# A change to a kernel

A Trainium2 kernel in Tile. Each change is traced through the code before it is run; then its result is given, and at the end why.

## The inputs

From the reference program:

~~~python
kernel_name = 'mk_xattn_ffn_d1_seqx_r2_5da952'
~~~

The reference program's inputs, by name, type and shape:

~~~text
x: float32 [16, 512, 512]
ctx_2048: float32 [16, 512, 1024]
mask_BxS2_if0: int32 [16, 512]
L0_xattn_W_in: float32 [512, 512]
L0_xattn_b_in: float32 [512]
L0_xattn_g_res: float32 [512]
L0_xattn_g_init: float32 [1024]
L0_ffn_W_r: float32 [512, 512]
L0_ffn_W_k: float32 [512, 512]
L0_ffn_W_v: float32 [512, 512]
L0_ffn_mu_r: float32 [512]
L0_ffn_mu_k: float32 [512]
~~~

## The kernel

This version passes the check below.

~~~python
import heapq
import math
from contextlib import ExitStack
import numpy as np
import concourse.bass as bass
import concourse.tile as tile
from concourse import mybir
from concourse._compat import with_exitstack
F32 = mybir.dt.float32
F32R = mybir.dt.float32r
F16 = mybir.dt.float16
BF16 = mybir.dt.bfloat16
I32 = mybir.dt.int32
AF = mybir.ActivationFunctionType
ALU = mybir.AluOpType
PSUM = bass.MemoryType.PSUM
DRAM = bass.MemoryType.DRAM
P = 128
T = 512
D = 512
DG = 1024
NJ = 4
NC = 4
J = range(NJ)
EPSILON = 0.001
BCOEF = float(np.exp(np.float32(-EPSILON)))
ADEC = -math.expm1(-EPSILON)
PE, DVE, ACT, POOL, SP = "tensor", "vector", "scalar", "gpsimd", "sync"
ENGINES = (PE, DVE, ACT, POOL, SP)
INF = 1e9
HOP = 0.2
TINY = 4.0
FLEX = 12.0
BACKLOG = 1.5
DMA = {"hw": (0.5, 1.2, 2.0), "sw": (1.4, 1.2, 4.0)}
class Piece:
    def __init__(self, n, engines, fn, reads, writes, new, due, moves, early, at, port, lead):
        self.n, self.engines, self.fn, self.new, self.port = n, engines, fn, new, port
        self.names = {k[0] for k in reads} | {k[0] for k in writes} | set(new)
        self.due, self.moves, self.early, self.at, self.lead = due, moves, early, at, lead
        self.queue = "sw" if engines[0][0] == POOL else "hw"
        self.before, self.after = set(), set()
        self.late, self.ready, self.done = due, 0.0, False
    def span(self):
        s = min(c for _, c in self.engines)
        return self.lead + s + (sum(DMA[self.queue]) + self.moves if self.moves else HOP)
class Plan:
    def __init__(self, slots):
        self.slots = slots
        self.pieces, self.writer, self.readers = [], {}, {}
    def add(self, engines, fn, reads=(), writes=(), new=None, due=INF, moves=0.0, early=INF, at=None, port=(), lead=0.0):
        p = Piece(len(self.pieces), engines, fn, reads, writes, new or {}, due, moves, early, at, port, lead)
        for k in reads:
            if k in self.writer:
                p.before.add(self.writer[k])
            self.readers.setdefault(k, []).append(p.n)
        for k in writes:
            if k in self.writer:
                p.before.add(self.writer[k])
            p.before.update(self.readers.pop(k, ()))
            self.writer[k] = p.n
        p.before.discard(p.n)
        for q in p.before:
            self.pieces[q].after.add(p.n)
        self.pieces.append(p)
    def deadlines(self):
        ps = self.pieces
        users, home = {}, {}
        for p in ps:
            for k in p.names:
                users.setdefault(k, []).append(p)
            home.update({k: p for k in p.new})
        for _ in range(3):
            for p in reversed(ps):
                for a in p.after:
                    p.late = min(p.late, ps[a].late - p.span())
            for kind, n in self.slots.items():
                ks = sorted((k for k in home if home[k].new[k][0] == kind), key=lambda k: home[k].late)
                for k, k2 in zip(ks, ks[n:]):
                    for p in users[k]:
                        p.late = min(p.late, home[k2].late - p.span())
        for p in ps:
            if p.at is not None:
                p.late = p.at
            elif p.engines[0][0] == PE and p.due < INF:
                p.late = max(p.late, p.due - EASE)
        self.left = {k: len(u) for k, u in users.items()}
        self.turn = {kind: sorted((p.late, p.n) for p in ps for v in p.new.values() if v[0] == kind)
                     for kind in self.slots}
    def order(self):
        self.deadlines()
        ps = self.pieces
        free = {k: list(range(n)) for k, n in self.slots.items()}
        held, idle = {}, {e: 1.3 if e == PE else 1.0 for e in ENGINES}
        queue = {e: [] for e in ENGINES}
        wait = [len(p.before) for p in ps]
        events, out = [], []
        dma = {"hw": 1.6, "sw": 0.0}
        port = {DVE: 0.0, POOL: 0.0}
        def offer(p):
            for e, _ in p.engines:
                heapq.heappush(queue[e], (p.late - (TINY if p.engines[0][1] < 0.15 else 0.0), p.n))
        for p in ps:
            if not wait[p.n]:
                offer(p)
        now, left = 0.0, len(ps)
        course = sorted((p for p in ps if p.engines[0][0] == PE), key=lambda p: -p.late)
        wake = [1.0, 1.3]
        while left:
            if not wake and not events:
                print("stuck at", now, {k: len(v) for k, v in free.items()}, "left", left)
                print("held", sorted((v, k) for k, v in held.items() if self.left[k]))
                for e in ENGINES:
                    print(e, [(round(l), ps[n].new, sorted(ps[n].names)) for l, n in sorted(queue[e])[:12] if not ps[n].done])
                raise RuntimeError("no piece can start")
            now = min(wake[0] if wake else INF, events[0][0] if events else INF)
            while wake and wake[0] <= now:
                heapq.heappop(wake)
            while events and events[0][0] <= now:
                _, what, n, e = heapq.heappop(events)
                p = ps[n]
                if what == 1:
                    for k in p.names:
                        self.left[k] -= 1
                        if not self.left[k] and k in held:
                            kind, s = held[k]
                            heapq.heappush(free[kind], s)
                else:
                    for a in p.after:
                        if (what == 2) == (ps[a].engines[0][0] == e and not p.moves):
                            wait[a] -= 1
                            if not wait[a]:
                                offer(ps[a])
            for e in ENGINES:
                if idle[e] > now:
                    continue
                while course and course[-1].done:
                    course.pop()
                at = course[-1].late if course else INF
                aside, best = [], None
                while queue[e]:
                    item = heapq.heappop(queue[e])
                    p = ps[item[1]]
                    if p.done:
                        continue
                    slack = item[0] - at
                    cost = dict(p.engines)[e]
                    if slack > p.early or (len(p.engines) > 1 and e == DVE and slack > FLEX):
                        aside.append(item)
                        continue
                    if p.moves and e != POOL and (p.at or 0) > -7 and dma["hw"] > now + BACKLOG:
                        if not any(w > now and w < dma["hw"] - BACKLOG + 0.001 for w in wake):
                            heapq.heappush(wake, dma["hw"] - BACKLOG)
                        aside.append(item)
                        continue
                    take, ok = {}, True
                    for k, kinds in p.new.items():
                        for kind in kinds:
                            used = sum(1 for v in take.values() if v[0] == kind)
                            ahead = 0
                            for l, n in self.turn[kind]:
                                if (l, n) >= (p.late, p.n) or ahead >= len(free[kind]):
                                    break
                                ahead += not ps[n].done
                            if len(free[kind]) > used + ahead:
                                take[k] = (kind, sorted(free[kind])[used])
                                break
                        else:
                            ok = False
                            break
                    if not ok:
                        aside.append(item)
                        continue
                    best = p
                    break
                for item in aside:
                    heapq.heappush(queue[e], item)
                if best is None:
                    continue
                p = best
                for k, v in take.items():
                    free[v[0]].remove(v[1])
                    heapq.heapify(free[v[0]])
                    held[k] = v
                p.done = True
                left -= 1
                cost = dict(p.engines)[e]
                begin = now
                if e in p.port:
                    begin = max(now, port[POOL if e == DVE else DVE])
                    port[e] = begin + cost
                idle[e] = begin + cost
                heapq.heappush(wake, idle[e])
                end = begin + cost
                if p.moves:
                    first, last, _ = DMA[p.queue]
                    t = max(dma[p.queue], end + first)
                    shared = max(0.0, dma["sw" if p.queue == "hw" else "hw"] - t)
                    t += min(2 * p.moves, p.moves + shared / 2)
                    dma[p.queue], end = t, t + last
                heapq.heappush(events, (end, 1, p.n, e))
                heapq.heappush(events, (end, 2, p.n, e))
                heapq.heappush(events, (end if p.moves else end + HOP, 0, p.n, e))
                out.append((now, e, p, take))
        self.end = max(v for v in idle.values())
        return out
class InOrder:
    def __init__(self, tc, engine):
        self._tc, self._engine = tc, engine
    def __getattr__(self, name):
        op = getattr(self._engine, name)
        def issue(*args, **kwargs):
            r = self._tc.keep_in_program_order(op(*args, **kwargs))
            self.last = r
            return r
        return issue
AFTER = mybir.DependencyInfo(mybir.DependencyClass.Sync, mybir.DependencyReason.DATA)
SLOTS = {"x": 3, "raw": 2, "cx": 5, "op": 16, "tmp": 8, "ps": 4, "tr": 4}
SHAPES = {
    "x": [P, NJ, D],
    "raw": [P, 2, T],
    "cx": [P, DG],
    "op": [P, 2, T],
    "tmp": [P, D],
    "ps": [P, D],
    "tr": [P, D],
}
PASS = 0.935
PERIOD = lambda i: (("a", i + 1), ("k", i))
TAT = {0: (0, 1), 2: (2, 3)}
AHEAD = 20.0
EASE = 1.0
NLATE = 3
LEAD = 12.0
LOADS = ["raw1", "x0"]
B_DUE, P_DUE = 10.0, 31.0
START = [("a", 0), ("a", 1), ("t", 0), ("a", 2), ("k", 0)]
T0 = 11.0
ON_ACT = (2, 3, 5, 6, 7, 10, 11)
@with_exitstack
def block_kernel(
    ctx: ExitStack,
    tc: tile.TileContext,
    x: bass.AP,
    xT: bass.AP,
    cx: bass.AP,
    mask: bass.AP,
    winT: bass.AP,
    brow: bass.AP,
    ginit: bass.AP,
    wrT: bass.AP,
    wkT: bass.AP,
    wvT: bass.AP,
    cols_d: bass.AP,
    consts_d: bass.AP,
    tri_d: bass.AP,
    out: bass.AP,
):
    nc = tc.nc
    NB = x.shape[0]
    pe, dve, act, pool, sp = (InOrder(tc, getattr(nc, e)) for e in ENGINES)
    by_name = dict(zip(ENGINES, (pe, dve, act, pool, sp)))
    cpool = ctx.enter_context(tc.tile_pool(name="cpool", bufs=1))
    pools = {
        k: ctx.enter_context(
            tc.tile_pool(name=k, bufs=1, **({"space": PSUM} if k in ("ps", "tr") else {}))
        )
        for k in SLOTS
    }
    spool = ctx.enter_context(tc.tile_pool(name="spool", bufs=3))
    dpool = ctx.enter_context(tc.tile_pool(name="dpool", bufs=4, space=DRAM))
    tri = cpool.tile([P, P], F16, name="tri")
    ones = cpool.tile([P, P], F16, name="ones")
    mean = cpool.tile([P, P], F32, name="mean")
    consts = cpool.tile([P, 3, P], F32, name="consts")
    iota, scan_m, ident = consts[:, 0], consts[:, 1], consts[:, 2]
    bc = cpool.tile([P, 2, D], F32, name="bc")
    g_bc, b_bc = bc[:, 0], bc[:, 1]
    cols = cpool.tile([P, 3, NC], F32, name="cols")
    g_c, mu = cols[:, 0], cols[:, 1:3]
    om = cpool.tile([P, 2, NC], F32, name="om")
    msk = cpool.tile([P, NC, NB], I32, name="msk")
    mhalf = cpool.tile([P, NJ], F32, name="mhalf")
    plug = cpool.tile([P, NB, NJ], I32, name="plug")
    hj = cpool.tile([P, 2, NC, NB], F32, name="hj")
    ohj = cpool.tile([P, NC, NB, NJ], F16, name="ohj")
    wh = {k: cpool.tile([P, NC, D], F32R, name=f"wh{k}") for k in "akrv"}
    wl = {k: cpool.tile([P, NC, D], F32R, name=f"wl{k}") for k in "akrv"}
    junk = cpool.tile([P, DG], BF16, name="junk")
    S = {}
    plan = Plan(SLOTS)
    spec = {}
    def add(engines, fn, r=(), w=(), new=None, **kw):
        if isinstance(engines[0], str):
            engines = (engines,)
        kinds = {}
        for n, v in (new or {}).items():
            kinds[n], spec[n] = v[0], v[1:]
        if engines is HI:
            kw["port"] = (DVE,)
        elif engines is LO:
            kw["port"] = (DVE, POOL)
        elif engines[0][0] == POOL and "moves" not in kw:
            kw["port"] = (POOL,)
        plan.add(engines, fn, r, w, kinds, **kw)
    def K(name, *parts):
        return [(name, p) for p in (parts or (0,))]
    OP = (("op",), [P, 2, T], F32R)
    STAGE = (("op",), [P, 2, D], F32)
    TMP = (("tmp",), [P, D], F32)
    PS = (("ps",), [P, D], F32)
    PST = (("ps", "tr"), [P, D], F32)
    TRP = (("tr", "ps"), [P, D], F32)
    TR = (("tr",), [P, D], F32)
    HI = ((ACT, 0.52), (DVE, 0.34))
    LO = ((DVE, 0.61), (POOL, 1.26))
    def copy(e, o, i):
        (e.tensor_copy if e is dve else e.copy)(o, i)
    def small(eng, cost, fn, r=(), w=(), **kw):
        add((eng, cost), fn, r, w, **kw)
    nc.vector.memset(mhalf, -0.5)
    nc.vector.memset(ones, 1.0)
    nc.vector.memset(mean, 1.0 / D)
    warm = cpool.tile([P, NJ], F32, name="warm")
    hot = S["hot"] = pools["tmp"].tile([P, D], F16, tag="tmp7", name="hot")
    dve.memset(hot, 0.0)
    act.activation(warm, mhalf, AF.Sigmoid)
    wsrc = {
        "a": winT.rearrange("(p cc) e -> p cc e", cc=NC),
        "k": wkT.rearrange("(cc p) e -> p cc e", p=P),
        "r": wrT.rearrange("(cc p) e -> p cc e", p=P),
        "v": wvT.rearrange("(cc p) e -> p cc e", p=P),
    }
    def load_w(k, eng=SP, early=INF, at=None):
        for h in range(2):
            n = f"ws{k}{h}"
            add((eng, 0.5 if eng == SP else 0.1),
                lambda e, n=n, h=h: e.dma_start(S[n], wsrc[k][:, 2 * h : 2 * h + 2]), (), K(n, 0, 1),
                new={n: STAGE}, moves=1.55, early=early, at=at)
    def st(k, c):
        return S[f"ws{k}{c // 2}"][:, c % 2]
    def hi_w(k, c):
        add(HI, lambda e: copy(e, wh[k][:, c], st(k, c)), K(f"ws{k}{c // 2}", c % 2), K(f"wh{k}", c))
    def lo_w(k, c):
        add(LO, lambda e: e.tensor_tensor(wl[k][:, c], st(k, c), wh[k][:, c].bitcast(F32), ALU.subtract),
            K(f"ws{k}{c // 2}", c % 2) + K(f"wh{k}", c), K(f"wl{k}", c))
    W2 = lambda nm, w: (wh, wl)[w][nm]
    QW = ((0, 0), (0, 1), (1, 0))
    def load_raw(b, eng=SP, early=INF, at=None):
        for h in range(2):
            n = f"raw{b}_{h}"
            add((eng, 0.5 if eng == SP else 0.1),
                lambda e, n=n, h=h: e.dma_start(
                    S[n], xT[b].rearrange("(p cc) t -> p cc t", cc=NC)[:, 2 * h : 2 * h + 2]),
                (), K(n), new={n: (("raw",), [P, 2, T], F32)}, moves=1.55, early=early, at=at)
    def load_x(b, eng=SP, early=INF, at=None):
        n = f"x{b}"
        add((eng, 0.5 if eng == SP else 0.1),
            lambda e: e.dma_start(S[n], x[b].rearrange("(p j) d -> p j d", j=NJ)),
            (), K(n, *J), new={n: (("x",), [P, NJ, D], F32)}, moves=3.1, early=early, at=at)
    def load_ctx(b, j, eng=SP, early=INF, at=None):
        n = f"cx{b}_{j}"
        add((eng, 0.5 if eng == SP else 0.1),
            lambda e: e.dma_start(S[n], cx[b].rearrange("(p j) d -> p j d", j=NJ)[:, j]),
            (), K(n), new={n: (("cx",), [P, DG], F32)}, moves=1.55, early=early, at=at)
    def split_x(b, c):
        n, rn = f"xh{b}_{c}", f"raw{b}_{c // 2}"
        add(HI, lambda e: copy(e, S[n][:, 0], S[rn][:, c % 2]), K(rn), K(n, 0), new={n: OP}, early=40)
        add(LO, lambda e: e.tensor_tensor(S[n][:, 1], S[rn][:, c % 2], S[n][:, 0].bitcast(F32), ALU.subtract),
            K(rn) + K(n, 0), K(n, 1))
    def small_tile(n, shape, bufs=3):
        S[n] = spool.tile(shape, F32, tag=n.rstrip("0123456789_"), name=n, bufs=bufs)
        return S[n]
    def stat1(b, j, on_act=False):
        n, s = f"x{b}", f"mv{b}_{j}"
        if on_act:
            def sums(e):
                e.activation(junk[:, :D], S[n][:, j], AF.Copy, accum_out=small_tile(s, [P, 2], 12)[:, 0:1])
            def mean(e):
                e.tensor_scalar(S[s][:, 1:2], S[s][:, 0:1], -1.0 / D, None, ALU.mult)
            def var(e):
                e.activation(junk[:, :D], S[n][:, j], AF.Square, bias=S[s][:, 1:2], accum_out=S[s][:, 0:1])
            add((ACT, 0.65), sums, K(n, j), K(s))
            add((DVE, 0.07), mean, K(s), K(s, 1))
            add((ACT, 0.74), var, K(n, j) + K(s, 1), K(s))
        else:
            def stats(e):
                q = small_tile(f"st{b}_{j}", [P, 6], 4)
                e.bn_stats(q, S[n][:, j])
                e.bn_aggr(small_tile(s, [P, 2], 12), q)
            add((DVE, 0.8), stats, K(n, j), K(s))
    def rs1(b, js):
        def scale(e):
            r = S[f"rs{b}"] if f"rs{b}" in S else small_tile(f"rs{b}", [P, NJ])
            for j in js:
                if 4 * b + j in ON_ACT:
                    e.tensor_scalar(r[:, j : j + 1], S[f"mv{b}_{j}"][:, 0:1], (1.0 + 1e-5) / D, 1e-10,
                                    ALU.mult, ALU.add)
                else:
                    e.tensor_scalar(r[:, j : j + 1], S[f"mv{b}_{j}"][:, 1:2], 1.0 + 1e-5, 1e-10,
                                    ALU.mult, ALU.add)
        js = list(js)
        sl = slice(js[0], js[-1] + 1)
        add((DVE, 0.07 * len(js)), scale, [k for j in js for k in K(f"mv{b}_{j}")], K(f"rs{b}", *js))
        add((POOL, 0.53 if len(js) == 1 else 0.98),
            lambda e: e.tensor_tensor(S[f"rs{b}"][:, sl], S[f"rs{b}"][:, sl], mhalf[:, sl], ALU.pow),
            (), K(f"rs{b}", *js))
    def add_b(b):
        if b == 0:
            for j in J:
                add(LO, lambda e, j=j: e.tensor_tensor(S["x0"][:, j], S["x0"][:, j], b_bc, ALU.add),
                    K("b_bc"), K("x0", j))
        else:
            add((POOL, 1.17),
                lambda e: e.dma_start(S[f"x{b}"], b_bc.unsqueeze(1).broadcast_to([P, NJ, D]), accum_op=ALU.add),
                K("b_bc"), K(f"x{b}", *J), moves=5.8)
    def sq(b, j):
        def fn(e):
            if j == 0:
                small_tile(f"sq{b}", [P, NJ])
            e.activation(junk, S[f"cx{b}_{j}"], AF.Square, accum_out=S[f"sq{b}"][:, j : j + 1])
        add((ACT, 1.07), fn, K(f"cx{b}_{j}") + (K(f"sq{b}", "a") if j else []),
            K(f"sq{b}", j) if j else K(f"sq{b}", 0, "a"), early=40)
    def sq_end(b, js):
        js = list(js)
        sl = slice(js[0], js[-1] + 1)
        k = K(f"sq{b}", *js)
        add((DVE, 0.07), lambda e: e.tensor_scalar(S[f"sq{b}"][:, sl], S[f"sq{b}"][:, sl], 1.0 / DG, 1e-5,
                                                  ALU.mult, ALU.add), (), k)
        add((POOL, 0.53 if len(js) == 1 else 0.98),
            lambda e: e.tensor_tensor(S[f"sq{b}"][:, sl], S[f"sq{b}"][:, sl], mhalf[:, sl], ALU.pow), (), k)
    def scan_u(b, j, one_go=False):
        n = f"cx{b}_{j}"
        u = lambda: S[n][:, :D]
        q = lambda: S[f"sq{b}"][:, j : j + 1]
        if one_go:
            add((DVE, 0.66), lambda e: e.scalar_tensor_tensor(u(), u(), q(), g_bc, ALU.mult, ALU.mult),
                K("g_bc") + K(f"sq{b}", j), K(n), port=(DVE,))
        else:
            add((ACT, 0.61), lambda e: e.activation(u(), u(), AF.Copy, scale=q()), K(f"sq{b}", j), K(n), early=40)
            add((POOL, 1.23), lambda e: e.tensor_tensor(u(), u(), g_bc, ALU.mult), K("g_bc"), K(n))
        if j:
            m = f"cx{b}_{j - 1}"
            add((DVE, 0.6), lambda e: e.scalar_tensor_tensor(u(), S[m][:, :D], ADEC, u(), ALU.mult, ALU.add),
                K(m), K(n), port=(DVE,))
    def scan(b):
        def carry(e):
            e.matmul(S[f"pc{b}"], scan_m, S[f"cx{b}_{NJ - 1}"][:, :D], start=True, stop=True)
        add((PE, PASS), carry, K(f"cx{b}_{NJ - 1}") + K("consts"), K(f"pc{b}"), new={f"pc{b}": PST if b == 0 else PS},
            lead=LEAD if b > 1 else 0.0)
        for j in J:
            n = f"cx{b}_{j}"
            add((DVE, 0.6),
                lambda e, n=n, j=j: e.scalar_tensor_tensor(
                    S[n][:, :D], S[f"pc{b}"], ADEC ** (j + 1), S[n][:, :D], ALU.mult, ALU.add),
                K(f"pc{b}"), K(n))
            def put(e, n=n, j=j):
                if f"dr{b}" not in S:
                    S[f"dr{b}"] = dpool.tile([T, D], F32, tag="dr", name=f"dr{b}")
                e.dma_start(S[f"dr{b}"].rearrange("(p j) d -> p j d", j=NJ)[:, j], S[n][:, :D])
            add((SP, 0.5), put, K(n), K(f"dr{b}", j), moves=0.73)
    def a_mm(b, j, due, kind=PS):
        n = f"pa{b}_{j}"
        sl = slice(j * P, (j + 1) * P)
        for k, (q, w) in enumerate(QW):
            def fn(e, k=k, q=q, w=w):
                for c in range(NC):
                    e.matmul(S[n], S[f"xh{b}_{c}"][:, q, sl], W2("a", w)[:, c],
                             start=(k == 0 and c == 0), stop=(k == 2 and c == NC - 1))
            add((PE, PASS), fn, [y for c in range(NC) for y in K(f"xh{b}_{c}", q) + K("wla" if w else "wha", c)],
                K(n), new={n: kind} if k == 0 else None, due=due + k * PASS, early=AHEAD)
    def a_first():
        ns = [f"pa0_{j}" for j in J]
        for k, (q, w) in enumerate(QW):
            for c in range(NC):
                def fn(e, k=k, q=q, w=w, c=c):
                    for j in J:
                        e.matmul(S[ns[j]], S[f"xh0_{c}"][:, q, j * P : (j + 1) * P], W2("a", w)[:, c],
                                 start=(k == 0 and c == 0), stop=(k == 2 and c == NC - 1))
                add((PE, PASS), fn, K(f"xh0_{c}", q) + K("wla" if w else "wha", c), [K(n)[0] for n in ns],
                    new={n: TRP for n in ns} if k == c == 0 else None, due=due["a", 0, 0] + (4 * k + c) * PASS, early=AHEAD)
    def a_end(b, j):
        n = f"x{b}"
        add((DVE, 0.66),
            lambda e: e.scalar_tensor_tensor(
                S[n][:, j], S[f"pa{b}_{j}"], S[f"rs{b}"][:, j : j + 1], S[n][:, j], ALU.mult, ALU.add),
            K(f"pa{b}_{j}") + K(f"rs{b}", j), K(n, j))
    def gather(b, j):
        add((POOL, 1.04),
            lambda e: e.indirect_dma_start(
                out=S[f"x{b}"][:, j], out_offset=None, in_=S[f"dr{b}"],
                in_offset=bass.IndirectOffsetOnAxis(ap=plug[:, b, j : j + 1], axis=0), compute_op=ALU.add),
            K(f"dr{b}", *J) + K("plug", b), K(f"x{b}", j), moves=2.0)
    def norm2(b, j):
        s = f"r{b}_{j}"
        def stats(e):
            q = small_tile(f"sb{b}_{j}", [P, 6], 4)
            r = small_tile(s, [P, 4], 8)
            e.bn_stats(q, S[f"x{b}"][:, j])
            e.bn_aggr(r[:, 2:4], q)
            e.tensor_scalar(r[:, 0:1], r[:, 3:4], 1e-5, None, ALU.add)
        add((DVE, 1.0), stats, K(f"x{b}", j), K(s))
        add((POOL, 0.53), lambda e: e.tensor_tensor(S[s][:, 0:1], S[s][:, 0:1], mhalf[:, 0:1], ALU.pow), (), K(s))
        add((DVE, 0.07),
            lambda e: e.scalar_tensor_tensor(S[s][:, 1:2], S[s][:, 2:3], -1.0, S[s][:, 0:1], ALU.mult, ALU.mult),
            (), K(s))
        n = f"y{b}_{j}"
        add((ACT, 0.71),
            lambda e: e.activation(S[n], S[f"x{b}"][:, j], AF.Identity, scale=S[s][:, 0:1], bias=S[s][:, 1:2]),
            K(s) + K(f"x{b}", j), K(n), new={n: TMP})
    def transp(b, j, due):
        ns = [f"tr{b}_{c}" for c in range(NC)]
        def fn(e):
            for c in range(NC):
                e.transpose(S[ns[c]][:, j * P : (j + 1) * P], S[f"y{b}_{j}"][:, c * P : (c + 1) * P], ident)
        add((PE, 0.43), fn, K(f"y{b}_{j}") + K("consts") + (K(f"tra{b}") if j else []),
            [y for n in ns for y in K(n, j)] + ([] if j else K(f"tra{b}")),
            new=None if j else {n: TR for n in ns}, due=due)
    def mix(b, w, c, early):
        n, m, pt = f"pv{b}_{w}_{c}", f"m{b}_{w}_{c}", f"tr{b}_{c}"
        def prev(e):
            o = om[:, w, c : c + 1]
            dve.memset(S[n][:, 0:1], 0.0)
            e.activation(S[n][:, P:], S[pt][:, : T - P], AF.Copy, scale=o)
            e.activation(S[n][:, 1:P], S[pt][:, T - P : T - 1], AF.Copy, scale=o)
        add((ACT, 0.73), prev, K(pt, *J) + K("om"), K(n), new={n: TMP}, early=early)
        add((DVE, 0.66),
            lambda e: e.scalar_tensor_tensor(S[n], S[pt], mu[:, w, c : c + 1], S[n], ALU.mult, ALU.add),
            K(pt, *J), K(n))
        add(HI, lambda e: copy(e, S[m][:, 0], S[n]), K(n), K(m, 0), new={m: OP})
        add(LO, lambda e: e.tensor_tensor(S[m][:, 1], S[n], S[m][:, 0].bitcast(F32), ALU.subtract),
            K(n) + K(m, 0), K(m, 1))
    def gemm(n, rk, due, lh, rh):
        for k, (q, w) in enumerate(QW):
            def fn(e, k=k, q=q, w=w):
                for c in range(NC):
                    e.matmul(S[n], lh(c, q, w), rh(c, q, w), start=(k == 0 and c == 0),
                             stop=(k == 2 and c == NC - 1))
            add((PE, PASS), fn, [y for c in range(NC) for y in rk(c, q, w)], K(n),
                new={n: PS} if k == 0 else None, due=due + k * PASS, early=AHEAD)
    def k_first():
        ns = [f"pk0_{d}" for d in range(NC)]
        for k, (q, w) in enumerate(QW):
            for c in range(NC):
                def fn(e, k=k, q=q, w=w, c=c):
                    for d in range(NC):
                        e.matmul(S[ns[d]], W2("k", w)[:, c, d * P : (d + 1) * P], S[f"m0_1_{c}"][:, q],
                                 start=(k == 0 and c == 0), stop=(k == 2 and c == NC - 1))
                add((PE, PASS), fn, K(f"m0_1_{c}", q) + K("wlk" if w else "whk", c), [K(n)[0] for n in ns],
                    new={n: PS for n in ns} if k == c == 0 else None, due=due["k", 0, 0] + (4 * k + c) * PASS, early=AHEAD)
    def k_mm(b, d, due):
        sl = slice(d * P, (d + 1) * P)
        if b:
            gemm(f"pk{b}_{d}", lambda c, q, w: K(f"m{b}_1_{c}", q) + K("wlk" if w else "whk", c), due,
                 lambda c, q, w: W2("k", w)[:, c, sl], lambda c, q, w: S[f"m{b}_1_{c}"][:, q])
        n, p, t = f"kr{b}_{d}", f"pk{b}_{d}", f"ka{b}_{d}"
        add((ACT, 0.48), lambda e: e.activation(S[n], S[p], AF.Relu), K(p), K(n), new={n: TMP})
        add((DVE, 0.6), lambda e: e.scalar_tensor_tensor(S[n], S[p], 0.0, S[n], ALU.max, ALU.mult), K(p), K(n))
        add(HI, lambda e: copy(e, S[t][:, 0], S[n]), K(n), K(t, 0), new={t: OP})
        add(LO, lambda e: e.tensor_tensor(S[t][:, 1], S[n], S[t][:, 0].bitcast(F32), ALU.subtract),
            K(n) + K(t, 0), K(t, 1))
    def r_mm(b, j, due):
        sl = slice(j * P, (j + 1) * P)
        gemm(f"pr{b}_{j}", lambda c, q, w: K(f"m{b}_0_{c}", q) + K("wlr" if w else "whr", c), due,
             lambda c, q, w: S[f"m{b}_0_{c}"][:, q, sl], lambda c, q, w: W2("r", w)[:, c])
        n = f"sg{b}_{j}"
        add((ACT, 0.48), lambda e: e.activation(S[n], S[f"pr{b}_{j}"], AF.Sigmoid), K(f"pr{b}_{j}"), K(n),
            new={n: TMP})
    def v_mm(b, j, due):
        sl = slice(j * P, (j + 1) * P)
        gemm(f"pw{b}_{j}", lambda c, q, w: K(f"ka{b}_{c}", q) + K("wlv" if w else "whv", c), due,
             lambda c, q, w: S[f"ka{b}_{c}"][:, q, sl], lambda c, q, w: W2("v", w)[:, c])
        n = f"sg{b}_{j}"
        add((DVE, 0.6), lambda e: e.tensor_tensor(S[n], S[f"pw{b}_{j}"], S[n], ALU.mult), K(f"pw{b}_{j}"), K(n))
        add(LO, lambda e: e.tensor_tensor(S[f"x{b}"][:, j], S[f"x{b}"][:, j], S[n], ALU.add),
            K(n), K(f"x{b}", j))
    def store(b, j0, j1, due):
        add((SP, 0.5),
            lambda e: e.dma_start(out[b].rearrange("(p j) d -> p j d", j=NJ)[:, j0:j1], S[f"x{b}"][:, j0:j1]),
            K(f"x{b}", *range(j0, j1)), (), moves=0.73 * (j1 - j0), due=due)
    def boundaries():
        def limbs(e):
            lm = S["lm"]
            e.tensor_scalar(lm[:, :, 0], msk, 2047, None, ALU.bitwise_and)
            e.tensor_scalar(lm[:, :, 1], msk, 11, 2047, ALU.arith_shift_right, ALU.bitwise_and)
            e.tensor_scalar(lm[:, :, 2], msk, 22, None, ALU.arith_shift_right)
            e.tensor_copy(S["lh"], lm)
        LI = (("tmp",), [P, NC, 3, NB], I32)
        add((DVE, 2.1), limbs, K("msk"), K("lh"), new={"lm": LI, "lh": (("tmp",), [P, NC, 3, NB], F16)})
        def sums(e):
            for c in range(NC):
                for k in range(c + 1):
                    e.matmul(S["pcum"][:, c], tri if k == c else ones, S["lh"][:, k],
                             start=(k == 0), stop=(k == c))
        add((PE, 0.26), sums, K("lh") + K("tri"), K("pcum"), new={"pcum": (("ps", "tr"), [P, NC, 3, NB], F32)})
        C3 = (("tmp",), [P, 3, NC, NB], I32)
        def join(e):
            cum, neg = S["cum"], S["neg"]
            for w in range(3):
                e.tensor_copy(cum[:, w], S["pcum"][:, :, w])
            for w, sh in ((1, 11), (2, 22)):
                e.tensor_scalar(cum[:, w], cum[:, w], sh, None, ALU.logical_shift_left)
            e.memset(neg, -1)
        add((DVE, 0.6), join, K("pcum"), K("cum") + K("neg"),
            new={"cum": C3, "neg": (("tmp",), [P, NC, NB], I32)})
        def total(e):
            cum = S["cum"]
            for t in (cum[:, 1], cum[:, 2], msk, S["neg"]):
                e.tensor_tensor(cum[:, 0], cum[:, 0], t, ALU.add)
        add((POOL, 1.2), total, K("neg"), K("cum"))
        add((DVE, 0.1),
            lambda e: e.tensor_scalar(S["neg"], S["cum"][:, 0], 31, T, ALU.arith_shift_right, ALU.bitwise_and),
            K("cum"), K("neg"))
        add((POOL, 0.25), lambda e: e.tensor_tensor(S["cum"][:, 0], S["cum"][:, 0], S["neg"], ALU.add),
            K("neg"), K("cum"))
        def rows_of(e):
            cum = S["cum"]
            e.tensor_scalar(cum[:, 1], cum[:, 0], 2, None, ALU.arith_shift_right)
            e.tensor_scalar(cum[:, 2], cum[:, 0], 3, None, ALU.bitwise_and)
            e.tensor_copy(hj, cum[:, 1:3])
            e.tensor_tensor(
                ohj,
                hj[:, 1].unsqueeze(3).broadcast_to([P, NC, NB, NJ]),
                iota[:, 0:NJ].unsqueeze(1).unsqueeze(1).broadcast_to([P, NC, NB, NJ]),
                ALU.is_equal,
            )
        add((DVE, 0.8), rows_of, K("cum") + K("consts"), K("hj"), due=B_DUE)
    def plugs(b0, n):
        cp = f"cp{b0}"
        cnt = lambda: S[cp][:, : n * NJ].rearrange("p (b j) -> p b j", j=NJ)
        pb = lambda: S[cp][:, n * NJ :]
        for b in range(b0, b0 + n):
            oh = f"oh{b}"
            add((DVE, 0.6),
                lambda e, b=b, oh=oh: e.tensor_tensor(
                    S[oh], hj[:, 0, :, b].unsqueeze(2).broadcast_to([P, NC, P]),
                    iota.unsqueeze(1).broadcast_to([P, NC, P]), ALU.is_equal),
                K("hj") + K("consts"), K(oh), new={oh: (("tmp",), [P, NC, P], F16)}, early=25)
            def count(e, b=b, oh=oh):
                for c in range(NC):
                    e.matmul(cnt()[:, b - b0], S[oh][:, c], ohj[:, c, b], start=(c == 0), stop=(c == NC - 1))
            add((PE, 0.1), count, K(oh) + K("hj") + (K(cp, "a") if b > b0 else []),
                K(cp, b) + ([] if b > b0 else K(cp, "a")),
                new=None if b > b0 else {cp: (("ps", "tr"), [P, n * (NJ + 1)], F32)})
        def marks(e):
            bm = S[f"bm{b0}"] = spool.tile([P, n, NJ], F16, tag="bm", name=f"bm{b0}")
            e.tensor_scalar(bm, cnt(), 1.0, None, ALU.min)
            for j in range(1, NJ):
                e.tensor_tensor(bm[:, :, j], bm[:, :, j], bm[:, :, j - 1], ALU.add)
        add((DVE, 1.3), marks, K(cp, *range(b0, b0 + n)), K(f"bm{b0}"))
        add((PE, 0.05), lambda e: e.matmul(pb(), tri, S[f"bm{b0}"][:, :, NJ - 1], start=True, stop=True),
            K(f"bm{b0}") + K("tri"), K(cp, "p"))
        def index(e):
            pf = spool.tile([P, n, NJ], F32, tag="pf", name=f"pf{b0}")
            e.tensor_tensor(pf, S[f"bm{b0}"], pb().unsqueeze(2).broadcast_to([P, n, NJ]), ALU.add)
            e.tensor_scalar(pf, pf, -1.0, 0.0, ALU.add, ALU.max)
            e.tensor_copy(plug[:, b0 : b0 + n], pf)
        add((DVE, 0.5), index, K(cp, "p"), K("plug", *range(b0, b0 + n)), due=INF if b0 else P_DUE)
    due, t = {}, T0
    def slot(key, cost=3 * PASS):
        nonlocal t
        due[key] = t
        t += cost
    for what, b in START:
        if b < NB:
            for j in J:
                slot((what, b, j), 0.43 if what == "t" else 3 * PASS)
    for i in range(NB):
        n1 = i + 1 < NB
        for what, b in PERIOD(i):
            if b < NB and (what, b, 0) not in due:
                for j in J:
                    slot((what, b, j))
        for k, (w, j) in enumerate((("r", 0), ("r", 1), ("v", 0), ("r", 2), ("v", 1), ("r", 3), ("v", 2), ("v", 3))):
            slot((w, i, j))
            if n1:
                for jj in TAT.get(k, ()):
                    slot(("t", i + 1, jj), 0.43)
            if k == 4 and i + 2 < NB:
                t += PASS
        due["end", i] = t
    add((ACT, 0.1), lambda e: e.dma_start(cols, cols_d), (), K("cols"), moves=0.06, at=-9.5)
    load_w("a", at=-9)
    for k in range(2):
        add((ACT, 0.1), lambda e, k=k: e.dma_start(S[f"in{k}"], (ginit[0:D], brow)[k].unsqueeze(0)), (),
            K(f"in{k}"), new={f"in{k}": (("tmp",), [1, D], F32)}, moves=0.01, at=-9)
    load_raw(0, at=-8)
    add((SP, 0.5), lambda e: e.dma_start(msk, mask), (), K("msk"), moves=0.06, at=-7)
    add((SP, 0.5), lambda e: e.dma_start(tri, tri_d), (), K("tri"), moves=0.09, at=-7)
    add((SP, 0.5), lambda e: e.dma_start(consts, consts_d), (), K("consts"), moves=0.55, at=-7)
    add((DVE, 0.07), lambda e: e.tensor_scalar(om, mu, -1.0, 1.0, ALU.mult, ALU.add), K("cols"), K("om"))
    def heat(e):
        for _ in range(14):
            e.matmul(S["heat"], ones, hot, start=True, stop=True)
    add((PE, 6.0), heat, (), (), new={"heat": PS}, due=0.0)
    def scaled(c):
        def fn(e):
            if c:
                e.scalar_tensor_tensor(S["gw"], st("a", c), g_c[:, c : c + 1], S["gw"], ALU.mult, ALU.add)
            else:
                e.tensor_scalar(S["gw"], st("a", 0), g_c[:, 0:1], None, ALU.mult)
        add((DVE, 0.66 if c else 0.34), fn, K(f"wsa{c // 2}", c % 2) + K("cols"), K("gw"),
            new=None if c else {"gw": TMP}, at=3.0 + 0.1 * c)
    for c in range(NC):
        scaled(c)
    add((PE, PASS), lambda e: e.matmul(S["pm"], mean, S["gw"], start=True, stop=True), K("gw"), K("pm"),
        new={"pm": PS}, at=4.0)
    boundaries()
    for k in range(2):
        add((PE, PASS), lambda e, k=k: e.matmul(S[f"row{k}"], mean[0:1], S[f"in{k}"], start=True, stop=True),
            K(f"in{k}"), K(f"row{k}"), new={f"row{k}": PS}, at=5.0 + k)
        add((ACT, 0.48), lambda e, k=k: e.activation(bc[:, k], S[f"row{k}"], AF.Copy, scale=(BCOEF * D, D)[k]),
            K(f"row{k}"), K(("g_bc", "b_bc")[k]))
    for c in range(NC):
        split_x(0, c)
    for c in range(NC):
        add((DVE, 0.66),
            lambda e, c=c: e.scalar_tensor_tensor(st("a", c), st("a", c), g_c[:, c : c + 1], S["pm"],
                                                  ALU.mult, ALU.subtract),
            K("pm"), K(f"wsa{c // 2}", c % 2))
        hi_w("a", c)
    for c in range(NC):
        lo_w("a", c)
    for j in J:
        load_ctx(0, j, at=-6)
    at = {k: i - 5 for i, k in enumerate(LOADS)}
    load_x(0, at=at.get("x0"))
    if NB > 1:
        load_raw(1, at=at.get("raw1"))
        load_x(1, at=at.get("x1"))
    load_w("k", at=at.get("wk"))
    plugs(0, 1)
    if NB > 1:
        plugs(1, min(3, NB - 1))
    def prepare_batch(b):
        first = b == 0
        if b:
            for j in J:
                load_ctx(b, j, SP, 30 if b < 3 else 50, at=at.get(f"cx{b}_{j}"))
        if b > 1:
            load_raw(b, SP, 30 if b < 3 else 50, at=at.get(f"raw{b}"))
            load_x(b, SP, 25 if b < 3 else INF, at=at.get(f"x{b}"))
        if b == 1:
            load_w("r", SP, 25)
            for c in range(NC):
                hi_w("r", c)
                lo_w("r", c)
            load_w("v", SP, 25)
            for c in range(NC):
                hi_w("v", c)
                lo_w("v", c)
        if b:
            for c in range(NC):
                split_x(b, c)
        for j in J:
            sq(b, j)
        for js in [(j,) for j in J] if b == 0 else [J]:
            sq_end(b, js)
        for j in J:
            scan_u(b, j, one_go=b == 0)
        scan(b)
        for j in J:
            stat1(b, j, on_act=4 * b + j in ON_ACT)
        for js in [(j,) for j in J] if first else [J]:
            rs1(b, js)
        late = b < NLATE
        add_b(b)
        if not late:
            for j in J:
                gather(b, j)
        if b == 0:
            a_first()
        for j in J:
            if b:
                a_mm(b, j, due["a", b, j], PST if b == 1 else PS)
            a_end(b, j)
        if late:
            for j in J:
                gather(b, j)
        for j in J:
            norm2(b, j)
        for j in J:
            transp(b, j, due["t", b, j])
    prepare_batch(0)
    for c in range(NC):
        hi_w("k", c)
        lo_w("k", c)
    if NB > 1:
        prepare_batch(1)
    for i in range(NB):
        if i + 2 < NB:
            prepare_batch(i + 2)
        for c in range(NC):
            mix(i, 1, c, INF)
        if i == 0:
            k_first()
        for d in range(NC):
            k_mm(i, d, due["k", i, d])
        for c in range(NC):
            mix(i, 0, c, 30)
        for j in J:
            r_mm(i, j, due["r", i, j])
        for j in J:
            v_mm(i, j, due["v", i, j])
        for j0, j1 in ((0, 2), (2, 4)) if i + 1 < NB else ((0, 2), (2, 3), (3, 4)):
            store(i, j0, j1, due["end", i] + 8)
        if i in (1, 4, 7):
            b0 = 4 * (i // 3 + 1)
            if b0 < NB:
                plugs(b0, min(4, NB - b0))
    passed, mark = [(0.0, None)], 0
    for start, e, p, take in plan.order():
        for n, (kind, s) in take.items():
            shape, dtype = spec[n]
            S[n] = pools[kind].tile(shape, dtype, tag=f"{kind}{s}", name=n)
        p.fn(by_name[e])
        last = by_name[e].last.ins
        if e == PE:
            passed.append((start + dict(p.engines)[PE] + HOP, last.name))
        elif e == SP and p.new:
            while mark + 1 < len(passed) and passed[mark + 1][0] <= start:
                mark += 1
            if passed[mark][1]:
                tc.add_manual_dep(last, passed[mark][1], AFTER, reason="transfers keep to the plan")
def prepare(inputs):
    A = {k: np.asarray(v) for k, v in inputs.items()}
    x = A["x"]
    NB = x.shape[0]
    c32 = np.ascontiguousarray
    q = np.arange(P)
    dlt = q[None, :] - q[:, None] - 1
    with np.errstate(under="ignore"):
        sc = np.where(dlt >= 0, np.exp(math.log(ADEC) * 4.0 * np.maximum(dlt, 0)), 0.0)
    return {
        "x": c32(x),
        "xT": c32(x.reshape(NB, P, NJ, D).transpose(0, 3, 2, 1)).reshape(NB, D, T),
        "cx": c32(A["ctx_2048"]),
        "mask": c32(A["mask_BxS2_if0"].reshape(NB, NC, P).transpose(2, 1, 0)),
        "winT": c32(A["L0_xattn_W_in"].T),
        "brow": c32(A["L0_xattn_b_in"]),
        "ginit": c32(A["L0_xattn_g_init"]),
        "wrT": c32(A["L0_ffn_W_r"].T),
        "wkT": c32(A["L0_ffn_W_k"].T),
        "wvT": c32(A["L0_ffn_W_v"].T),
        "cols_d": c32(
            np.stack(
                [
                    A["L0_xattn_g_res"].reshape(P, NC),
                    A["L0_ffn_mu_r"].reshape(NC, P).T,
                    A["L0_ffn_mu_k"].reshape(NC, P).T,
                ],
                axis=1,
            )
        ),
        "consts_d": np.stack(
            [np.tile(q.astype(np.float32), (P, 1)), sc.astype(np.float32), np.eye(P, dtype=np.float32)],
            axis=1,
        ),
        "tri_d": (q[:, None] < q[None, :]).astype(np.float16),
    }
def kernel(**inputs):
    import concourse.bacc as bacc
    from concourse.bass_utils import run_bass_kernel_spmd
    arrays = prepare(inputs)
    nc = bacc.Bacc("TRN2", target_bir_lowering=False, num_devices=1)
    args = {
        k: nc.dram_tensor(k, v.shape, mybir.dt.from_np(v.dtype), kind="ExternalInput").ap()
        for k, v in arrays.items()
    }
    o = nc.dram_tensor("out", arrays["x"].shape, F32, kind="ExternalOutput").ap()
    with tile.TileContext(nc) as tc:
        block_kernel(tc, **args, out=o)
    r = run_bass_kernel_spmd(nc, [arrays], core_ids=[0])
    return r.results[0]["out"]
~~~

## The check

Each version is built for the chip and then run in the instruction-level simulator with its race detector on. The run must end, and the outputs must be finite and agree with the reference within bounds. A version can fail by a data race, a semaphore race, a deadlock, NaN or inf, wrong values, a read of memory that it has not written, or a refusal by the build. The simulator fills memory that was never written with NaN and refuses most reads of bytes that still belong to an earlier tile. Tile gives a tile its slot at its first write; tiles of one tag take their slots in the order in which the code first writes them, while other ready work may be reordered; a deadlock over slots is found when the kernel is built.

## Change 1, to the kernel above

~~~diff
--- before.py
+++ after.py
@@ -32,6 +32,7 @@
 TINY = 4.0
 FLEX = 12.0
 BACKLOG = 1.5
+ROWS = 1.95
 DMA = {"hw": (0.5, 1.2, 2.0), "sw": (1.4, 1.2, 4.0)}
 class Piece:
     def __init__(self, n, engines, fn, reads, writes, new, due, moves, early, at, port, lead):
@@ -96,6 +97,7 @@
         wait = [len(p.before) for p in ps]
         events, out = [], []
         dma = {"hw": 1.6, "sw": 0.0}
+        rows = 0.0
         port = {DVE: 0.0, POOL: 0.0}
         def offer(p):
             for e, _ in p.engines:
@@ -153,6 +155,11 @@
                             heapq.heappush(wake, dma["hw"] - BACKLOG)
                         aside.append(item)
                         continue
+                    if p.moves and e == POOL and rows > now:
+                        if rows not in wake:
+                            heapq.heappush(wake, rows)
+                        aside.append(item)
+                        continue
                     take, ok = {}, True
                     for k, kinds in p.new.items():
                         for kind in kinds:
@@ -192,6 +199,8 @@
                 idle[e] = begin + cost
                 heapq.heappush(wake, idle[e])
                 end = begin + cost
+                if p.moves and e == POOL:
+                    rows = begin + ROWS
                 if p.moves:
                     first, last, _ = DMA[p.queue]
                     t = max(dma[p.queue], end + first)
@@ -232,6 +241,8 @@
 EASE = 1.0
 NLATE = 3
 LEAD = 12.0
+HI_DVE = False
+U_DVE = False
 LOADS = ["raw1", "x0"]
 B_DUE, P_DUE = 10.0, 31.0
 START = [("a", 0), ("a", 1), ("t", 0), ("a", 2), ("k", 0)]
@@ -297,7 +308,7 @@
         for n, v in (new or {}).items():
             kinds[n], spec[n] = v[0], v[1:]
         if engines is HI:
-            kw["port"] = (DVE,)
+            kw["port"] = (DVE,) if HI_DVE else ()
         elif engines is LO:
             kw["port"] = (DVE, POOL)
         elif engines[0][0] == POOL and "moves" not in kw:
@@ -312,7 +323,7 @@
     PST = (("ps", "tr"), [P, D], F32)
     TRP = (("tr", "ps"), [P, D], F32)
     TR = (("tr",), [P, D], F32)
-    HI = ((ACT, 0.52), (DVE, 0.34))
+    HI = ((ACT, 0.52), (DVE, 0.34)) if HI_DVE else ((ACT, 0.52),)
     LO = ((DVE, 0.61), (POOL, 1.26))
     def copy(e, o, i):
         (e.tensor_copy if e is dve else e.copy)(o, i)
@@ -372,39 +383,36 @@
         S[n] = spool.tile(shape, F32, tag=n.rstrip("0123456789_"), name=n, bufs=bufs)
         return S[n]
     def stat1(b, j, on_act=False):
-        n, s = f"x{b}", f"mv{b}_{j}"
+        n, s = f"x{b}", f"mv{b}"
+        def mv():
+            return (S[s] if s in S else small_tile(s, [P, NJ, 2]))[:, j]
         if on_act:
+            m = f"me{b}_{j}"
             def sums(e):
-                e.activation(junk[:, :D], S[n][:, j], AF.Copy, accum_out=small_tile(s, [P, 2], 12)[:, 0:1])
+                e.activation(junk[:, :D], S[n][:, j], AF.Copy, accum_out=mv()[:, 0:1])
             def mean(e):
-                e.tensor_scalar(S[s][:, 1:2], S[s][:, 0:1], -1.0 / D, None, ALU.mult)
+                e.tensor_scalar(small_tile(m, [P, 1], 8), mv()[:, 0:1], -(D**-1.5), None, ALU.mult)
             def var(e):
-                e.activation(junk[:, :D], S[n][:, j], AF.Square, bias=S[s][:, 1:2], accum_out=S[s][:, 0:1])
-            add((ACT, 0.65), sums, K(n, j), K(s))
-            add((DVE, 0.07), mean, K(s), K(s, 1))
-            add((ACT, 0.74), var, K(n, j) + K(s, 1), K(s))
+                e.activation(junk[:, :D], S[n][:, j], AF.Square, scale=D**-0.5, bias=S[m], accum_out=mv()[:, 1:2])
+            add((ACT, 0.65), sums, K(n, j), K(s, j))
+            add((DVE, 0.07), mean, K(s, j), K(m))
+            add((ACT, 0.74), var, K(n, j) + K(m), K(s, j))
         else:
             def stats(e):
                 q = small_tile(f"st{b}_{j}", [P, 6], 4)
                 e.bn_stats(q, S[n][:, j])
-                e.bn_aggr(small_tile(s, [P, 2], 12), q)
-            add((DVE, 0.8), stats, K(n, j), K(s))
+                e.bn_aggr(mv(), q)
+            add((DVE, 0.8), stats, K(n, j), K(s, j))
     def rs1(b, js):
+        js = list(js)
+        sl = slice(js[0], js[-1] + 1)
         def scale(e):
             r = S[f"rs{b}"] if f"rs{b}" in S else small_tile(f"rs{b}", [P, NJ])
             for j in js:
-                if 4 * b + j in ON_ACT:
-                    e.tensor_scalar(r[:, j : j + 1], S[f"mv{b}_{j}"][:, 0:1], (1.0 + 1e-5) / D, 1e-10,
-                                    ALU.mult, ALU.add)
-                else:
-                    e.tensor_scalar(r[:, j : j + 1], S[f"mv{b}_{j}"][:, 1:2], 1.0 + 1e-5, 1e-10,
-                                    ALU.mult, ALU.add)
-        js = list(js)
-        sl = slice(js[0], js[-1] + 1)
-        add((DVE, 0.07 * len(js)), scale, [k for j in js for k in K(f"mv{b}_{j}")], K(f"rs{b}", *js))
+                e.tensor_scalar(r[:, j : j + 1], S[f"mv{b}"][:, j, 1:2], 1.0 + 1e-5, 1e-10, ALU.mult, ALU.add)
+        add((DVE, 0.07 * len(js)), scale, K(f"mv{b}", *js), K(f"rs{b}", *js))
         add((POOL, 0.53 if len(js) == 1 else 0.98),
-            lambda e: e.tensor_tensor(S[f"rs{b}"][:, sl], S[f"rs{b}"][:, sl], mhalf[:, sl], ALU.pow),
-            (), K(f"rs{b}", *js))
+            lambda e: e.tensor_tensor(S[f"rs{b}"][:, sl], S[f"rs{b}"][:, sl], mhalf[:, sl], ALU.pow), (), K(f"rs{b}", *js))
     def add_b(b):
         if b == 0:
             for j in J:
@@ -418,15 +426,17 @@
         def fn(e):
             if j == 0:
                 small_tile(f"sq{b}", [P, NJ])
-            e.activation(junk, S[f"cx{b}_{j}"], AF.Square, accum_out=S[f"sq{b}"][:, j : j + 1])
+            e.activation(junk, S[f"cx{b}_{j}"], AF.Square, scale=DG**-0.5, accum_out=S[f"sq{b}"][:, j : j + 1])
         add((ACT, 1.07), fn, K(f"cx{b}_{j}") + (K(f"sq{b}", "a") if j else []),
             K(f"sq{b}", j) if j else K(f"sq{b}", 0, "a"), early=40)
     def sq_end(b, js):
         js = list(js)
         sl = slice(js[0], js[-1] + 1)
         k = K(f"sq{b}", *js)
-        add((DVE, 0.07), lambda e: e.tensor_scalar(S[f"sq{b}"][:, sl], S[f"sq{b}"][:, sl], 1.0 / DG, 1e-5,
-                                                  ALU.mult, ALU.add), (), k)
+        def eps(e):
+            for j in js:
+                e.tensor_scalar(S[f"sq{b}"][:, j : j + 1], S[f"sq{b}"][:, j : j + 1], 1e-5, None, ALU.add)
+        add((DVE, 0.07 * len(js)), eps, (), k)
         add((POOL, 0.53 if len(js) == 1 else 0.98),
             lambda e: e.tensor_tensor(S[f"sq{b}"][:, sl], S[f"sq{b}"][:, sl], mhalf[:, sl], ALU.pow), (), k)
     def scan_u(b, j, one_go=False):
@@ -500,10 +510,10 @@
             e.bn_aggr(r[:, 2:4], q)
             e.tensor_scalar(r[:, 0:1], r[:, 3:4], 1e-5, None, ALU.add)
         add((DVE, 1.0), stats, K(f"x{b}", j), K(s))
-        add((POOL, 0.53), lambda e: e.tensor_tensor(S[s][:, 0:1], S[s][:, 0:1], mhalf[:, 0:1], ALU.pow), (), K(s))
+        add((POOL, 0.53),
+            lambda e: e.tensor_tensor(S[s][:, 0:1], S[s][:, 0:1], mhalf[:, 0:1], ALU.pow), (), K(s))
         add((DVE, 0.07),
-            lambda e: e.scalar_tensor_tensor(S[s][:, 1:2], S[s][:, 2:3], -1.0, S[s][:, 0:1], ALU.mult, ALU.mult),
-            (), K(s))
+            lambda e: e.tensor_scalar(S[s][:, 1:2], S[s][:, 2:3], S[s][:, 0:1], -1.0, ALU.mult, ALU.mult), (), K(s))
         n = f"y{b}_{j}"
         add((ACT, 0.71),
             lambda e: e.activation(S[n], S[f"x{b}"][:, j], AF.Identity, scale=S[s][:, 0:1], bias=S[s][:, 1:2]),
@@ -757,7 +767,7 @@
         for js in [(j,) for j in J] if b == 0 else [J]:
             sq_end(b, js)
         for j in J:
-            scan_u(b, j, one_go=b == 0)
+            scan_u(b, j, one_go=b == 0 or U_DVE)
         scan(b)
         for j in J:
             stat1(b, j, on_act=4 * b + j in ON_ACT)
@@ -808,13 +818,19 @@
             b0 = 4 * (i // 3 + 1)
             if b0 < NB:
                 plugs(b0, min(4, NB - b0))
-    passed, mark = [(0.0, None)], 0
+    passed, mark, shared = [(0.0, None)], 0, None
     for start, e, p, take in plan.order():
         for n, (kind, s) in take.items():
             shape, dtype = spec[n]
             S[n] = pools[kind].tile(shape, dtype, tag=f"{kind}{s}", name=n)
         p.fn(by_name[e])
         last = by_name[e].last.ins
+        if e in p.port:
+            if e == DVE:
+                shared = last.name
+            elif shared:
+                tc.add_manual_dep(last, shared, AFTER, reason="of VectorE's turn at the port that both read through")
+                shared = None
         if e == PE:
             passed.append((start + dict(p.engines)[PE] + HOP, last.name))
         elif e == SP and p.new:
~~~

### Trace

1. Inventory, in diff order.
 - `ROWS = 1.95` with `rows`: the planner sets aside POOL pieces with `moves`. No buffer is touched.
 - `HI_DVE`, `U_DVE` are False: `HI` becomes `((ACT, 0.52),)` with port `()`.
 - `stat1`: one `mv{b}` tile [P, 4, 2] (tag `mv`, 3 bufs) replaces four `mv{b}_{j}` tiles. New `me{b}_{j}` [P, 1] (tag `me`, 8 bufs).
 - `rs1`: one formula on `S[f"mv{b}"][:, j, 1:2]`.
 - `sq`, `sq_end`: 1/DG moves into the activation's scale; the epsilon is added column by column.
 - `norm2`: `scalar_tensor_tensor` becomes `tensor_scalar` with a pointer scalar and an immediate.
 - `scan_u`: `one_go=b == 0 or U_DVE`.
 - Emission loop: `shared` and a manual dependency from a POOL piece to an earlier DVE one.

2. Throttle. Can `rows > now` stall the planner for ever? After a gather at begin 40.0, `rows` is 41.95. A second gather at 41.04 is put aside and `heapq.heappush(wake, rows)` runs once, guarded by `rows not in wake`. At 41.95 `now` equals that same float, so `rows > now` is false and the gather goes on. `rows` changes only when a POOL move is picked. The loop is live on this path.

3. `HI` on ACT alone. Every user (`split_x`, `hi_w`, `mix`, `k_mm`) calls `copy(e, ...)`, and ACT takes `e.copy`, with an F32R output. The Trainium skill lists a plain copy as ScalarE work, and this route was already one of two. `e in p.port` tests an empty tuple, which is harmless. `if engines is HI` still matches the same object, and `isinstance(engines[0], str)` is false because `engines[0]` is a tuple.

4. Could the altered costs make `order()` raise "no piece can start"? `span()` grows from 0.34 to 0.52 for HI pieces, so `late` shifts slightly, and slots are still reserved in `late` order by `turn`. The FLEX test applies only to pieces with several engines. Nothing printed shows a cycle of held slots, but the heuristic cannot be fully run by hand. Residual risk remains here.

5. `mv{b}` creation. For b=0, j=0,1 are not in `ON_ACT`, j=2,3 are. The first emitted stat calls `mv()`, finds no `S["mv0"]`, makes the tile and writes its columns in that instruction; later calls find it. `mean` calls `mv()` after `sums`, through K(s, j). `[:, j]` gives [P, 2], which is what `bn_aggr` writes. For ACT rows, column 0 is written by `sums` and column 1 by `var`; `scale` reads only `[:, j, 1:2]`. No column is read before it is written.

6. Plan keys: `sums` writes (s, j); `mean` reads (s, j) and writes (m, 0); `var` reads (m, 0) and (n, j) and writes (s, j); `scale` reads (s, j) for its `js`. So `S[m]` exists when `var` is emitted. Real synchronisation is generated from tile accesses, covering the ACT-to-DVE-to-ACT chain. Writes of different j land in different columns.

7. Slots of `mv`. Does `rstrip("0123456789_")` merge tags? "mv0" gives `mv`, "me0_2" gives `me`; neither matches `st`, `sb`, `rs`, `sq`, `r`, `bm` or `pf`. With 3 slots, mv3 needs an earlier mv released. Its first writer reads x3, and `"x": 3` means x3 needs one of x0..x2 finished, including that batch's `a_end`, which needs its `rs` and hence its `scale`. In the usual order x0 goes first, so mv0's last read is emitted well before mv3's first write. Even if x1 freed first, batch 1's `scale` would have come before that, so an earlier mv would be released all the same. A forward wait is not indicated.

8. `me`: `ON_ACT` is (2, 3, 5, 6, 7, 10, 11), seven tiles against 8 bufs, so no slot is reused at all.

9. Values. Column 0 holds the sum s. `mean` gives -s·D^-1.5 = -(s/D)/sqrt(D). Square of (x·D^-0.5 + that) is (x - s/D)²/D, and the accumulated sum is the variance, the meaning `bn_aggr` gives column 1. `rs1` forms var·(1+1e-5)+1e-10 for both, matching the old `(1.0 + 1e-5) / D` on the raw sum. The results agree up to rounding.

10. `sq`: (x·DG^-0.5)² sums to the mean square. `eps` then adds 1e-5 over `js`: one column per call for b=0, four for later batches, where `js` is `J`. Same result as `1.0 / DG, 1e-5`. An immediate scale is an ordinary ACTIVATE operand, and the skill states that scale is applied before the function. `Square` with a [P, 1] bias was there before.

11. `norm2`: `tensor_scalar(col1, col2, col0, -1.0, mult, mult)` is -mean·rstd, the old product. One fp32 pointer scalar plus an fp32 immediate: the skill's restriction is that two pointer scalars share a dtype, which does not bite here. Column 0 was powered on POOL by the piece before, ordered by K(s), and every operand spans the same partitions.

12. Manual dependency. Direction: the existing use makes `last` wait for `passed[mark][1]`, an earlier name; the new one makes the POOL piece's last instruction wait for `shared`, emitted earlier on DVE. Could that close a cycle? Both queues keep emission order and every such edge points backward in emission, so it adds no forward wait. In `total` only the last of four adds carries the edge; the others simply run sooner. `prev` in `mix` moves `dve.last`, but `shared` is taken straight after a DVE piece's own `fn`. POOL DMA pieces have an empty port and get no edge. An edge may repeat one tracked already, which demands nothing new.

13. Space: `mv` falls from 12 small tiles to 3 and `me` adds 8, so 11 stand against 12. PSUM is unchanged.

14. Weighing. Algebra, naming, operand forms and edge direction all close. The riskiest new access is the shared `mv{b}` tile on 3 slots, closed by `"x": 3` together with `a_end` needing `rs{b}`. What is left is the planner reaching a stuck state under the new costs, which no printed line shows. The forecast is that the version passes.

Verdict before the run: it passes the check (chance of passing: 84 in 100).

### Result

The version passed the check.

## Why change 1 passed

A near version was refused by the build:

~~~text
AssertionError: tensor_scalar on nc.gpsimd: op0=add and op1=pow must each be one of bypass, add, subtract, mult, max, min, is_equal, is_gt, is_ge, is_le, is_lt, the Pool engine's TENSOR_SCALAR op set (neuron-cc: NCC_IXCG966 "Instruction engine check failed (Pool)"; a bit-vector op pair is a Vector-engine-only form there, NCC_IBIR766). not_equal and the bit-vector ops run on nc.vector.tensor_scalar; divide, pow, mod and abs_max on neither engine's tensor_scalar
  line 881, in kernel: block_kernel(tc, **args, out=o)
  line 819, in block_kernel: p.fn(by_name[e])
  line 434, in <lambda>: lambda e: e.tensor_scalar(S[f"sq{b}"][:, sl], S[f"sq{b}"][:, sl], 1e-5, -0.5, ALU.add, ALU.pow), (), k)
[cut]
~~~

From that version to this one (the hunks that bear on the fault; one other is left out):

~~~diff
--- before.py
+++ after.py
@@ -409,6 +409,9 @@
         def scale(e):
             r = S[f"rs{b}"] if f"rs{b}" in S else small_tile(f"rs{b}", [P, NJ])
-            e.tensor_scalar(r[:, sl], S[f"mv{b}"][:, sl, 1], 1e-10 / (1.0 + 1e-5), -0.5, ALU.add, ALU.pow)
-        add((POOL, 0.53 if len(js) == 1 else 0.98), scale, K(f"mv{b}", *js), K(f"rs{b}", *js))
+            for j in js:
+                e.tensor_scalar(r[:, j : j + 1], S[f"mv{b}"][:, j, 1:2], 1.0 + 1e-5, 1e-10, ALU.mult, ALU.add)
+        add((DVE, 0.07 * len(js)), scale, K(f"mv{b}", *js), K(f"rs{b}", *js))
+        add((POOL, 0.53 if len(js) == 1 else 0.98),
+            lambda e: e.tensor_tensor(S[f"rs{b}"][:, sl], S[f"rs{b}"][:, sl], mhalf[:, sl], ALU.pow), (), K(f"rs{b}", *js))
     def add_b(b):
         if b == 0:
@@ -431,6 +434,10 @@
         sl = slice(js[0], js[-1] + 1)
         k = K(f"sq{b}", *js)
+        def eps(e):
+            for j in js:
+                e.tensor_scalar(S[f"sq{b}"][:, j : j + 1], S[f"sq{b}"][:, j : j + 1], 1e-5, None, ALU.add)
+        add((DVE, 0.07 * len(js)), eps, (), k)
         add((POOL, 0.53 if len(js) == 1 else 0.98),
-            lambda e: e.tensor_scalar(S[f"sq{b}"][:, sl], S[f"sq{b}"][:, sl], 1e-5, -0.5, ALU.add, ALU.pow), (), k)
+            lambda e: e.tensor_tensor(S[f"sq{b}"][:, sl], S[f"sq{b}"][:, sl], mhalf[:, sl], ALU.pow), (), k)
     def scan_u(b, j, one_go=False):
         n = f"cx{b}_{j}"
@@ -502,7 +509,8 @@
             e.bn_stats(q, S[f"x{b}"][:, j])
             e.bn_aggr(r[:, 2:4], q)
-        add((DVE, 0.92), stats, K(f"x{b}", j), K(s))
+            e.tensor_scalar(r[:, 0:1], r[:, 3:4], 1e-5, None, ALU.add)
+        add((DVE, 1.0), stats, K(f"x{b}", j), K(s))
         add((POOL, 0.53),
-            lambda e: e.tensor_scalar(S[s][:, 0:1], S[s][:, 3:4], 1e-5, -0.5, ALU.add, ALU.pow), (), K(s))
+            lambda e: e.tensor_tensor(S[s][:, 0:1], S[s][:, 0:1], mhalf[:, 0:1], ALU.pow), (), K(s))
         add((DVE, 0.07),
             lambda e: e.tensor_scalar(S[s][:, 1:2], S[s][:, 2:3], S[s][:, 0:1], -1.0, ALU.mult, ALU.mult), (), K(s))
~~~

It holds because every inverse square root stays split in two. VectorE adds the epsilon with plain `ALU.add` or `ALU.mult, ALU.add`, and only then does POOL raise to -0.5 with a `tensor_tensor` of `ALU.pow` against a slice of `mhalf`.

The change rewrites `rs1`, `sq_end` and `norm2` around that split and could most easily have broken there, by folding epsilon and power into one POOL instruction. The line that keeps it right in `sq_end` is `e.tensor_scalar(S[f"sq{b}"][:, j : j + 1], S[f"sq{b}"][:, j : j + 1], 1e-5, None, ALU.add)` on DVE, followed by the POOL `tensor_tensor`.

The near version wrote `e.tensor_scalar(S[f"sq{b}"][:, sl], S[f"sq{b}"][:, sl], 1e-5, -0.5, ALU.add, ALU.pow)` on POOL, and the build stopped on that line: `op1=pow` is outside the Pool engine's TENSOR_SCALAR op set. The deciding rule comes from the message, which adds that pow runs on neither engine's `tensor_scalar`. By the same rule the near version's `rs1` and `norm2` lines would likely be refused too (not run).

On a chip. No chip run of this version is shown, and a pass in the simulator leaves that open.

The trace in hindsight. Step 4 misquotes a figure: 0.34 and 0.52 are the cheapest engine costs of an HI piece, and `span()` adds `HOP`, so it grows from 0.54 to 0.72. Steps 9 to 11 decided it: the algebra and the operand forms. The gap is that no step asked which instruction may carry `ALU.pow`; step 11 takes "Column 0 was powered on POOL" without testing the op, so the near version's fault was never weighed.

Recounted: seven `me` tiles against 8 bufs, and `rows` 40.0 + 1.95 = 41.95.

The pass settles step 4's doubt about a stuck planner and step 7's about the three `mv` slots, for the inputs run. Step 4 rested on not running the planner by hand, and step 7 on a guess at due order.

To carry over. When a change regroups an epsilon add and a power, check each ALU op against the set that the instruction form accepts on its engine: here `pow` is refused in `tensor_scalar` but builds in a POOL `tensor_tensor`.
